# A change to a kernel

A Trainium2 kernel in raw Bass. Each change is traced through the code before it is run; then its result is given, and at the end why.

## The inputs

From the reference program:

~~~python
kernel_name = 'mk_macaron_d2_jaxref_r8_14e3b7'
~~~

The reference program's inputs, by name, type and shape:

~~~text
L0_attn_hidden_states: float32 [4, 512, 128]
L0_attn_attention_mask: float32 [4, 128]
L0_attn_rel_embeddings: float32 [64, 128]
L0_attn_Wq: float32 [128, 128]
L0_attn_bq: float32 [128]
L0_attn_Wk: float32 [128, 128]
L0_attn_bk: float32 [128]
L0_attn_Wv: float32 [128, 128]
L0_attn_bv: float32 [128]
L0_attn_Wo: float32 [128, 128]
L0_attn_bo: float32 [128]
L0_attn_ln_scale: float32 [128]
L0_attn_ln_bias: float32 [128]
L0_ffn_switch_w: float32 [128, 8]
L0_ffn_switch_b: float32 [8]
L0_ffn_w1: float32 [8, 128, 512]
L0_ffn_b1: float32 [8, 512]
L0_ffn_w2: float32 [8, 512, 128]
L0_ffn_b2: float32 [8, 128]
L1_attn_Wk: float32 [128, 128]
L1_attn_bk: float32 [128]
L1_attn_Wq: float32 [128, 128]
L1_attn_bq: float32 [128]
L1_attn_Wv: float32 [128, 128]
L1_attn_bv: float32 [128]
L1_attn_Wp: float32 [128, 128]
L1_attn_bp: float32 [128]
L1_ffn_signatures_raw: float32 [64, 128]
L1_ffn_knot_values: float32 [8]
L1_ffn_temperature: float32 [1]
L1_ffn_compress_w1: float32 [128, 32]
L1_ffn_compress_b1: float32 [32]
L1_ffn_compress_w2: float32 [32, 2]
L1_ffn_compress_b2: float32 [2]
L1_ffn_spline_w1: float32 [64, 2, 16]
L1_ffn_spline_b1: float32 [64, 16]
L1_ffn_spline_w2: float32 [64, 16, 1]
L1_ffn_spline_b2: float32 [64, 1]
L1_ffn_directions: float32 [64, 128]
L1_ffn_norm_gamma: float32 [128]
L1_ffn_norm_beta: float32 [128]
L1_ffn_output_scale: float32 [1]
~~~

## The kernel

This version passes the check below. Parts that the changes do not touch are left out, as marked.

~~~python
from contextlib import ExitStack, contextmanager
import numpy as np
import concourse.bass as bass
from concourse import mybir
F32 = mybir.dt.float32
BF16 = mybir.dt.bfloat16
I32 = mybir.dt.int32
ALU = mybir.AluOpType
ACT = mybir.ActivationFunctionType
AX = mybir.AxisListType
P = 128
B, S, D = 4, 512, 128
TILES = B * S // P
EXPERTS, FF = 8, 512
FC = FF // P
UNROLL = 8
SLOTS = TILES + EXPERTS - 1
UP_LAG, DOWN_LAG = 1, 3
AHEAD, OWNERS_AHEAD = 4, 4
ROW, XS_COLS = D + 4, D + 1
XS_PITCH = TILES * P + P
EMPTY_AT = EXPERTS * XS_PITCH
XS_ROWS = EMPTY_AT + EXPERTS * P
OWNER_BITS = 3
assert EXPERTS == 1 << OWNER_BITS
YS_ROWS = TILES * P + 2 * EXPERTS * P
FFN_LOADS = 3 + EXPERTS
SLAB_W1, SLAB_W2 = 0, FF
SLAB_B2 = SLAB_W2 + FC * D
SLAB_B1 = SLAB_B2 + D
SLAB = SLAB_B1 + FC
SIGS, CLUSTERS = 64, 8
PER = SIGS // CLUSTERS
KNOTS, GRID, COMP = 8, 16, 32
SCORES = CLUSTERS + SIGS
W1_AT, B1_AT, W2_AT, B2_AT, DIR_AT = 0, 2 * GRID, 3 * GRID, 4 * GRID, 4 * GRID + 1
PARAMS = DIR_AT + D
HEADS, DH = 16, 8
BUCKETS, MAX_REL = 32, 64
NB = S // 64
WIN = 192
GROUP = 4
GROUPS = HEADS // GROUP
T4 = S // P
def bucket(d):
    mid = BUCKETS // 2
    size = mid - 1 if -mid < d < mid else abs(d)
    if size <= mid:
        return size
    f = np.float32
    far = np.ceil(np.log(f(size) / f(mid)) / np.log(f((MAX_REL - 1) / mid)) * f(mid - 1)) + f(mid)
    return int(far) * (1 if d > 0 else -1)
def clipped(v):
    return min(max(v, 0), 2 * BUCKETS - 1)
def bucket_runs():
    pair = {d: (clipped(bucket(d) + BUCKETS), clipped(BUCKETS - bucket(-d))) for d in range(1 - S, S)}
    right = max(d for d in pair if all(pair[k] == pair[1 - S] for k in range(1 - S, d + 1)))
    left = min(d for d in pair if all(pair[k] == pair[S - 1] for k in range(d, S)))
    assert left <= 64 and right >= -64
    runs = []
    for d in range(right + 1, left):
        if runs and runs[-1][2:] == pair[d]:
            runs[-1] = (runs[-1][0], d, *pair[d])
        else:
            runs.append((d, d, *pair[d]))
    return runs, left, right, pair[S - 1], pair[1 - S]
RUNS, LEFT, RIGHT, LEFT_ROWS, RIGHT_ROWS = bucket_runs()
USED = sorted({r for run in RUNS for r in run[2:]} | set(LEFT_ROWS) | set(RIGHT_ROWS))
CUT = next(n for n in range(1, len(USED)) if USED[n] != USED[n - 1] + 1)
STRETCHES = [(USED[0], 0, CUT), (USED[CUT], CUT, len(USED) - CUT)]
NP_ = len(USED)
ROW_OF = {p: n for n, p in enumerate(USED)}
HUGE = 3.0e38
TABLE_ROWS = HEADS * NP_
FAR_PITCH = 1280
FAR_LEN = 384
MARGIN = 384
NARROW = 128
LEFT_ROW, RIGHT_ROW = ROW_OF[LEFT_ROWS[0]], ROW_OF[RIGHT_ROWS[0]]
assert LEFT_ROWS[0] == LEFT_ROWS[1] and RIGHT_ROWS[0] == RIGHT_ROWS[1]
TABLE_CHUNKS = 5
CHUNK = TABLE_ROWS // TABLE_CHUNKS
assert CHUNK * TABLE_CHUNKS == TABLE_ROWS and CHUNK % HEADS == 0 and CHUNK <= P
BATCH_CHUNKS = 2 * (TABLE_CHUNKS + 1)
EXT = TABLE_ROWS + P
NEAR_AT = {0: 0, 3: 576, 1: 896, 2: 1344}
# ... lines 87 to 92 stand in the diff
    for d0, d1, _, pk in RUNS:
        lo, hi = reach.get(pk, (WIN, 0))
        reach[pk] = (min(lo, 64 - d1), max(hi, 128 - d0))
    reach[LEFT_ROWS[1]] = (0, 128 - LEFT)
    reach[RIGHT_ROWS[1]] = (64 - RIGHT, WIN)
    starts = []
    for r in USED:
        lo, hi = reach.get(r, (0, 0))
        starts.append(next(c for c in (0, 64, 32) if hi == 0 or (lo >= c and hi <= c + NARROW)))
    groups = []
    for n, c in enumerate(starts):
        if groups and groups[-1][2] == c:
            groups[-1][1] = n + 1
        else:
            groups.append([n, n + 1, c])
    return starts, groups
NARROW_AT, NARROW_GROUPS = narrow_starts()
ROWS_CHUNK = CHUNK // HEADS
NARROW_PIECES = [[(max(n0, k * ROWS_CHUNK), min(n1, (k + 1) * ROWS_CHUNK), c) for n0, n1, c in NARROW_GROUPS
                  if n0 < (k + 1) * ROWS_CHUNK and n1 > k * ROWS_CHUNK] for k in range(TABLE_CHUNKS)]
ROW_LOADS = TABLE_CHUNKS + sum(len(p) for p in NARROW_PIECES)
def host_tables():
    p = np.arange(P)
    own = np.arange(S) // 64
    six = np.arange(6)[:, None]
    hot_low, hot_high = (own == six).astype(np.float32), (own == six + 2).astype(np.float32)
    none = np.zeros((6, S), np.float32)
    angle = np.outer(np.arange(S, dtype=np.float32), np.arange(D // 2, dtype=np.float32))[::-1].astype(np.float64)
    return {
        "own_head": (p[:, None] // DH == np.arange(HEADS)).astype(np.float32),
        "block_rows": np.stack([np.concatenate([none, none, hot_high, hot_low]),
                                np.concatenate([hot_low, hot_high, none, none])]),
        "cos_rows": np.repeat(np.cos(angle).astype(np.float32).T, 2, axis=0),
        "sin_rows": np.repeat(np.sin(angle).astype(np.float32).T, 2, axis=0) * np.where(p % 2, -1, 1).astype(np.float32)[:, None],
    }
def attention_dram(nc):
    def dram(n, shape, dt=F32):
        return nc.dram_tensor(n, shape, dt).ap()
    return {
        "stack": [dram(f"stacked_{n}", (MARGIN + B * HEADS * 32 * FAR_PITCH,)) for n in "qk"],
        "tab": [dram(f"position_{n}", (B, MARGIN + TABLE_ROWS * S + MARGIN)) for n in "qk"],
        "near": dram("near_terms", (B, P, 64, WIN)),
    }
def clear_semaphores(nc, sems):
    numbers = sorted(s.num for s in sems)
    starts = [n for n in numbers if n - 1 not in numbers]
    ends = [n + 1 for n in numbers if n + 1 not in numbers]
    with nc.Block() as block:
        @block.sync
        def _(sp):
            for first, end in zip(starts, ends):
                sp.sem_clear(range(first, end))
def constants_phase(nc, ctx, x, x_dram, xs_dram):
    def sb(n, shape, dt=F32):
        return ctx.enter_context(nc.sbuf_tensor(f"c_{n}", shape, dt))
    c = {
        "ident": sb("ident", [P, P]),
        "ones_b": sb("ones_b", [P, P], BF16),
        "earlier_b": sb("earlier_b", [P, P], BF16),
        "eps5": sb("eps5", [P, 1]),
        "eps7": sb("eps7", [P, 1]),
        "countdown8": sb("countdown8", [P, EXPERTS]),
        "tile_starts": sb("tile_starts", [P, TILES]),
        "earlier8": sb("earlier8", [P, EXPERTS, EXPERTS]),
        "slot_ids": sb("slot_ids", [P, SLOTS]),
        "segment_ids": sb("segment_ids", [P, KNOTS]),
        "expert_rows": sb("expert_rows", [P, EXPERTS]),
        "own_row": sb("own_row", [P, 1]),
        "token_ids": sb("token_ids", [P, TILES]),
        "blank": sb("blank", [P, 2 * EXPERTS, ROW]),
    }
    x_in = [ctx.enter_context(nc.semaphore(f"x_in{b}")) for b in range(B)]
    filled = ctx.enter_context(nc.semaphore("filled"))
    blank_ready = ctx.enter_context(nc.semaphore("blank_ready"))
    empty_out = ctx.enter_context(nc.semaphore("empty_out"))
    shaped = ctx.enter_context(nc.semaphore("shaped"))
    with nc.Block() as block:
        @block.sync
        def _(sp):
            for b in range(B):
# ... lines 173 to 215 left out
def ffn_phase(nc, kept, name, x, arrivals, consts, w, scratch_dram, aside=None, late=None):
    c = consts
    xs_dram, ys_dram = scratch_dram
    with ExitStack() as ctx:
        own_sems = []
        def sb(n, shape, dt=F32):
            return ctx.enter_context(nc.sbuf_tensor(f"{name}_{n}", shape, dt))
        def ps(n, shape, dt=F32):
            return ctx.enter_context(nc.psum_tensor(f"{name}_{n}", shape, dt))
        def sem(n):
            own_sems.append(ctx.enter_context(nc.semaphore(f"{name}_{n}")))
            return own_sems[-1]
        def soft_dma_sem(n):
            return kept.enter_context(nc.semaphore(f"{name}_{n}"))
# ... lines 230 to 250 left out
        first = sb("first", [P, TILES])
# ... lines 252 to 263 left out
        before = sb("before", [P, EXPERTS, EXPERTS])
# ... lines 265 to 309 left out
        def part_of(packed, at, n):
            expert = (packed & (EXPERTS - 1)).with_bounds(min_val=0, max_val=EXPERTS - 1)
            return experts[:, bass.ds(expert, 1), at:at + n].rearrange("p a k -> p (a k)")
        def load_results(queue, first, end):
            for j in range(UNROLL):
                queue.wait_ge(ys_out[j], 16 * len(range(j, SLOTS, UNROLL)))
            for b in range(first, end):
                queue.dma_start(yg[:, 4 * b:4 * b + 4, :], ys_dram[512 * b:512 * b + 512, :].rearrange("(t p) d -> p t d", p=P))\
                    .then_inc(gathered[b], 16)
        with nc.Block() as block:
            @block.sync
            def _(sp):
# ... lines 322 to 328 left out
                for dst, src in loads:
                    sp.dma_start(dst, src).then_inc(weights_in, 16)
# ... lines 331 to 345 left out
                def load_tokens(s, row):
# ... lines 347 to 352 left out
                    sp.dma_start(xs[:, j, 0:XS_COLS], xs_dram[bass.ds(row_of(row), P), :]).then_inc(xs_in[j], 16)
# ... lines 354 to 372 left out
            def _(pool):
                pool.tensor_copy(xn[:, :, D:D + 1], c["token_ids"][:, :].unsqueeze(2)).then_inc(ids_set, 1)
                pool.wait_ge(ids_set, 1)
                for t in range(TILES):
                    if t % 4 == 0:
                        pool.wait_ge(pos_ready, t // 4 + 1)
                    pool.indirect_dma_start(
                        xs_dram[:, :], bass.IndirectOffsetOnAxis(ap=pos_i[:, t:t + 1], axis=0),
                        xn[:, t, 0:XS_COLS], None).then_inc(scattered, 16)
                pool.wait_ge(blanks_ready, 1)
                for e in range(EXPERTS):
                    pool.indirect_dma_start(
                        xs_dram[:, :], bass.IndirectOffsetOnAxis(ap=blank_i[:, e:e + 1], axis=0),
                        c["blank"][:, e, 0:XS_COLS], None).then_inc(blanked[e], 16)
                for s in range(SLOTS):
                    pool.wait_ge(ys_ready, s + 1)
                    pool.indirect_dma_start(
                        ys_dram[:, :], bass.IndirectOffsetOnAxis(ap=token_i[:, s:s + 1], axis=0),
# ... lines 391 to 438 left out
            def _(dve):
# ... lines 440 to 470 left out
                def choose(g):
# ... lines 472 to 474 left out
                    done(dve.tensor_reduce(first[:, tiles], marks[:, tiles, :], AX.X, ALU.max))
                    done(dve.tensor_tensor(onehot[:, tiles, :], rev, first[:, tiles].unsqueeze(2).broadcast_to(wide), ALU.is_equal))
# ... lines 477 to 647 left out
class AttentionWeights:
    LOADS = 8
    BLOCK_STORES = 2 * B + 4
    def __init__(self, nc, ctx, name, consts, w, dram):
        self.nc, self.name, self.w, self.dram, self.ident = nc, name, w, dram, consts["ident"]
        self.own_sems = []
        def sb(n, shape):
            return ctx.enter_context(nc.sbuf_tensor(f"{name}_{n}", shape, F32))
        def sem(n):
            self.own_sems.append(ctx.enter_context(nc.semaphore(f"{name}_{n}")))
            return self.own_sems[-1]
        self.wext, self.row_bias = sb("wext", [P, 2, EXT]), sb("row_bias", [P, BATCH_CHUNKS])
# ... lines 660 to 666 left out
    def scratch(self):
        with ExitStack() as ctx:
            def sb(n, shape):
                return ctx.enter_context(self.nc.sbuf_tensor(f"{self.name}_{n}", shape, F32))
# ... lines 671 to 674 left out
            self.ps = ctx.enter_context(self.nc.psum_tensor(f"{self.name}_ps", [P, 2, S], F32))
            yield
    def load(self, sp):
        w = self.w
        for dst, src in ((self.wq, w["Wq"]), (self.wk, w["Wk"]), (self.rel, w["rel_embeddings"]), (self.own_head, w["own_head"]),
                         (self.bq, w["bq"].unsqueeze(1)), (self.bk, w["bk"].unsqueeze(1)), (self.wv, w["Wv"]),
                         (self.bv, w["bv"].unsqueeze(0).partition_broadcast(P))):
            sp.dma_start(dst[:, :], src).then_inc(self.loaded, 16)
    def store_blocks(self, sp, n):
        b, side = divmod(n, 2)
        dst = bass.AP(self.dram["stack"][side].tensor, MARGIN + (b * HEADS * 32 + 8) * FAR_PITCH,
                      [(32 * FAR_PITCH, HEADS), (FAR_PITCH, 24), (1, S)])
        src = bass.AP(self.w["block_rows"].tensor, side * 24 * S, [(0, HEADS), (S, 24), (1, S)])
        sp.dma_start(dst, src).then_inc(self.blocks_out, 16)
    def store_edges(self, sp):
        plain = self.w["block_rows"].tensor
        for side in range(2):
            for edge in (0, MARGIN + TABLE_ROWS * S):
                sp.dma_start(bass.AP(self.dram["tab"][side].tensor, edge, [(TAB_SPAN, B), (1, MARGIN)]),
                             bass.AP(plain, 0, [(0, B), (1, MARGIN)])).then_inc(self.blocks_out, 16)
    def multiply(self, pe):
# ... lines 696 to 714 left out
        for m in range(BATCH_CHUNKS):
            side, k = divmod(m, TABLE_CHUNKS + 1)
            last = pe.matmul(self.ps[:, 0, m:m + 1], self.pext[:, side, k * CHUNK:k * CHUNK + P], (self.bq, self.bk)[side][:, 0:1],
                             start=True, stop=True)
        last.then_inc(self.bias_psum, 1)
    def shape(self, dve):
        done = chain_on(dve, self.chain)
        inv = 1.0 / float(np.sqrt(np.float32(DH * 3)))
        pos, pext = self.pos, self.pext
        dve.wait_ge(self.w_turned, 1)
        dve.tensor_copy(self.turned_w[:, :], self.ps[:, 0, 0:2 * D + 2 * BUCKETS]).then_inc(self.w_ready, 1)
        dve.wait_ge(self.pos_psum, 1)
        done(dve.tensor_scalar(pos[:, :], self.ps[:, 1, 0:2 * BUCKETS], self.bk[:, 0:1], inv, ALU.add, ALU.mult))
        for p0, n0, n in STRETCHES:
            wide = (P, n, HEADS)
            last = dve.tensor_tensor(pext[:, 0, n0 * HEADS:(n0 + n) * HEADS].rearrange("p (r h) -> p r h", h=HEADS),
                                     pos[:, p0:p0 + n].unsqueeze(2).broadcast_to(wide),
                                     self.own_head[:, :].unsqueeze(1).broadcast_to(wide), ALU.mult)
        done(last)
        dve.tensor_copy(pext[:, 1, 0:TABLE_ROWS], pext[:, 0, 0:TABLE_ROWS])
        dve.tensor_scalar(pext[:, 0, TABLE_ROWS:], self.ident[:, :], inv, None, ALU.mult)
        dve.tensor_copy(pext[:, 1, TABLE_ROWS:], self.ident[:, :]).then_inc(self.pext_ready, 1)
    def copy(self, act):
        for side in range(2):
            act.wait_ge(self.wext_psum, 2 * side + 1)
            self.nc.scalar.copy(self.wext[:, side, 0:S], self.ps[:, 0, :]).then_inc(self.wext_copied, 1)
            act.wait_ge(self.wext_psum, 2 * side + 2)
            self.nc.scalar.copy(self.wext[:, side, S:], self.ps[:, 1, 0:EXT - S]).then_inc(self.wext_ready, 1)
        act.wait_ge(self.bias_psum, 1)
        self.nc.scalar.copy(self.row_bias[:, :], self.ps[:, 0, 0:BATCH_CHUNKS]).then_inc(self.wext_ready, 1)
class ClosingWeights:
    def __init__(self, nc, ctx, name, w):
        def sb(n):
            return ctx.enter_context(nc.sbuf_tensor(f"{name}_{n}", [P, D], F32))
        self.wo, self.bo, self.ln_scale, self.ln_bias = sb("wo"), sb("bo"), sb("ln_scale"), sb("ln_bias")
        self.transfers = [(self.wo, w["Wo"])] + [(dst, w[n].unsqueeze(0).partition_broadcast(P))
                                                 for dst, n in ((self.bo, "bo"), (self.ln_scale, "ln_scale"), (self.ln_bias, "ln_bias"))]
        self.loaded = ctx.enter_context(nc.semaphore(f"{name}_loaded"))
        self.shifted = ctx.enter_context(nc.semaphore(f"{name}_shifted"))
    def load(self, sp):
        for dst, src in self.transfers:
            sp.dma_start(dst[:, :], src).then_inc(self.loaded, 16)
def relative_attend(nc, kept, name, x, xn, heads_out, consts, aside, closing, dram):
    c = consts
    ident = c["ident"]
    wext, row_bias, wv, bv = aside.wext, aside.row_bias, aside.wv, aside.bv
    with ExitStack() as ctx:
        own_sems = []
        def sb(n, shape, dt=F32):
            return ctx.enter_context(nc.sbuf_tensor(f"{name}_{n}", shape, dt))
        def ps(n, shape, dt=F32):
            return ctx.enter_context(nc.psum_tensor(f"{name}_{n}", shape, dt))
        def sem(n):
            own_sems.append(ctx.enter_context(nc.semaphore(f"{name}_{n}")))
            return own_sems[-1]
        GROUPS_ALL = B * GROUPS
        QUADS = GROUPS_ALL * T4
        SLOTS_ = 6
        ROW_BUFS = 4
        EARLY = 2 * BATCH_CHUNKS
        stats, mv = sb("stats", [P, TILES, 6]), sb("mv", [P, TILES, 2])
        rstd, newton = sb("rstd", [P, TILES]), sb("newton", [P, 5, TILES])
        xnT = sb("xnT", [P, TILES, P])
        rows = sb("rows", [P, ROW_BUFS, S])
        v = sb("v", [P, TILES, HEADS, DH + 1])
        rows_q, rows_k = sb("rows_q", [P, NP_ * 64]), sb("rows_k", [P, NP_ * NARROW])
        near = sb("near", [P, 64 * WIN])
        qs, ks = sb("qs", [P, 2, S]), sb("ks", [P, 2, S])
        bias = sb("bias", [P, GROUP, BIAS_COLS])
        prob, neg_top = sb("prob", [P, SLOTS_, S]), sb("neg_top", [P, SLOTS_])
        probT = sb("probT", [P, 2, GROUP, T4, P])
        headT = sb("headT", [P, P])
        rate = sb("rate", [P, GROUP])
        ps_s = ps("ps_s", [P, GROUP, S])
        ps_t = ps("ps_t", [P, 2, T4, P])
        ps_c = ps("ps_c", [P, S])
        ps_g = ps("ps_g", [P, S])
        filled, chain = sem("filled"), sem("chain")
        var_ready, std_ready = sem("var_ready"), sem("std_ready")
        xn_ready, xT_psum, xT_ready = sem("xn_ready"), sem("xT_psum"), sem("xT_ready")
        v_psum, v_ready = sem("v_psum"), sem("v_ready")
        tab_psum, rows_ready = sem("tab_psum"), sem("rows_ready")
# ... lines 797 to 802 stand in the diff
        scores_psum, neg_ready, prob_ready, turned_psum = (
            sem("scores_psum"), sem("neg_ready"), sem("prob_ready"), sem("turned_psum"))
# ... lines 805 to 810 stand in the diff
            order = [*range(TABLE_CHUNKS), *range(TABLE_CHUNKS + 1, 2 * TABLE_CHUNKS + 1), TABLE_CHUNKS, 2 * TABLE_CHUNKS + 1]
            return order[k]
        def chunk_side(m):
            return m // (TABLE_CHUNKS + 1), m % (TABLE_CHUNKS + 1)
        def late_quad(cn):
            return cn - EARLY + 1
        def view(what, offset, *dims):
            t = what[:, :].tensor
            return bass.AP(t, offset, [(t.shape[1], P), *dims])
        def near_part(engine, q0, q1, between):
            for a in range(q0, q1, 16):
                for rows_, c0, c1 in ((LEFT_ROW, 0, a + 16 + 64 - LEFT), (RIGHT_ROW, a + 64 - RIGHT, WIN)):
                    last = engine.tensor_tensor(
                        view(near, a * WIN + c0, (WIN, 16), (1, c1 - c0)), view(rows_q, rows_ * 64 + a, (1, 16), (0, c1 - c0)),
                        view(rows_k, rows_ * NARROW + c0 - NARROW_AT[rows_], (0, 16), (1, c1 - c0)), ALU.add)
            between(last)
            for d0, d1, pq, pk in RUNS:
                at, width = q0 + 64 - d1, d1 - d0 + 1
                last = engine.tensor_tensor(
                    view(near, q0 * WIN + at, (WIN + 1, q1 - q0), (1, width)),
                    view(rows_q, ROW_OF[pq] * 64 + q0, (1, q1 - q0), (0, width)),
                    view(rows_k, ROW_OF[pk] * NARROW + at - NARROW_AT[ROW_OF[pk]], (1, q1 - q0), (1, width)), ALU.add)
            return last
        with nc.Block() as block:
            @block.sync
            def _(sp):
                span = TAB_SPAN
                def store_chunk(cn):
                    b, m = cn // BATCH_CHUNKS, chunk_of(cn % BATCH_CHUNKS)
                    side, k = chunk_side(m)
                    sp.wait_ge(rows_ready, cn + 1)
                    if k < TABLE_CHUNKS:
                        dst = bass.AP(dram["tab"][side].tensor, b * span + MARGIN + k * CHUNK * S, [(S, CHUNK), (1, S)])
                    else:
                        dst = bass.AP(dram["stack"][side].tensor, MARGIN + b * HEADS * 32 * FAR_PITCH,
                                      [(32 * FAR_PITCH, HEADS), (FAR_PITCH, DH), (1, S)])
                    sp.dma_start(dst, rows[0:chunk_rows(m), cn % ROW_BUFS, :]).then_inc(rows_out[cn % ROW_BUFS], 16)
                def wait_stored(count):
                    for k in range(ROW_BUFS):
                        sp.wait_ge(rows_out[k], 16 * len(range(k, count, ROW_BUFS)))
                def load_q_rows(b, k):
                    r = k * CHUNK // HEADS
                    sp.dma_start(view(rows_q, r * 64, (64, CHUNK // HEADS), (1, 64)),
                                 bass.AP(dram["tab"][0].tensor, b * span + MARGIN + r * HEADS * S,
                                         [(64, P), (HEADS * S, CHUNK // HEADS), (1, 64)])).then_inc(rows_in, 16)
                def load_k_rows(b, k):
                    for n0, n1, start in NARROW_PIECES[k]:
# ... lines 858 to 863 stand in the diff
                    side, row, first, suffix = ((0, LEFT_ROW, 8, True), (0, RIGHT_ROW, 14, False),
                                                (1, LEFT_ROW, 20, False), (1, RIGHT_ROW, 26, True))[part]
                    col = 128 if suffix else 64 - FAR_LEN
                    dst = bass.AP(dram["stack"][side].tensor, MARGIN + (b * HEADS * 32 + first) * FAR_PITCH + col,
                                  [(32 * FAR_PITCH, HEADS), (FAR_PITCH + 64, 6), (1, FAR_LEN)])
                    src = bass.AP(dram["tab"][side].tensor, b * span + MARGIN + row * HEADS * S + col,
                                  [(S, HEADS), (64, 6), (1, FAR_LEN)])
                    sp.dma_start(dst, src).then_inc(far_out, 16)
                def load_tiles(n):
                    for side, dst in enumerate((qs, ks)):
                        src = bass.AP(dram["stack"][side].tensor, MARGIN + n * GROUP * 32 * FAR_PITCH, [(FAR_PITCH, P), (1, S)])
                        sp.dma_start(dst[:, n % 2, :], src).then_inc(tiles_in[n % 2], 16)
                def load_bias(n, t):
                    for s in range(2):
                        src = bass.AP(dram["near"].tensor, n * GROUP * (NB * 64 * WIN) + (2 * t + s) * (64 * WIN),
                                      [(WIN, 64), (NB * 64 * WIN, GROUP), (1, WIN)])
                        at = NEAR_AT[t] + 64 * s
                        sp.dma_start(bias[64 * s:64 * s + 64, :, at:at + WIN], src).then_inc(bias_in[t], 16)
                closing.load(sp)
                def wait_chunk(cn):
                    sp.wait_ge(rows_out[cn % ROW_BUFS], 16 * (cn // ROW_BUFS + 1))
                for cn in range(2 * TABLE_CHUNKS):
                    store_chunk(cn)
                    if cn >= 3:
                        wait_chunk(cn - 2)
                        load_rows(0, cn - 3)
                wait_stored(2 * TABLE_CHUNKS)
                for m in range(2 * TABLE_CHUNKS - 3, 2 * TABLE_CHUNKS):
                    load_rows(0, m)
                sp.wait_ge(aside.blocks_out, 16 * aside.BLOCK_STORES)
                for part in range(4):
                    store_far(0, part)
                for cn in range(2 * TABLE_CHUNKS, EARLY):
                    store_chunk(cn)
                    if cn == BATCH_CHUNKS + 5:
                        wait_stored(BATCH_CHUNKS)
                        sp.wait_ge(far_out, 64)
                        load_tiles(0)
                sp.wait_ge(filled, 1)
                for n in range(GROUPS_ALL):
                    b, g = divmod(n, GROUPS)
                    if n:
                        if n >= 2:
                            sp.wait_ge(scores_psum, 16 * (n - 1))
                        if g == 0:
                            sp.wait_ge(far_out, 64 * (b + 1))
                            wait_stored(BATCH_CHUNKS * (b + 1))
                        load_tiles(n)
# ... lines 912 to 945 stand in the diff
                    steps += 1
                    last.then_inc(near_steps, 1)
# ... lines 948 to 958 stand in the diff
                pool.wait_ge(xT_psum, B)
                pool.tensor_tensor(xn[:, :, :], xn[:, :, :], closing.bo[:, :].unsqueeze(1).broadcast_to(full), ALU.add).then_inc(closing.shifted, 1)
                pool.tensor_tensor(x[:, :, :], x[:, :, :], closing.ln_bias[:, :].unsqueeze(1).broadcast_to(full), ALU.add).then_inc(closing.shifted, 1)
            @block.scalar
            def _(act):
                def root(n, a, e):
                    act.wait_ge(var_ready, n)
                    nc.scalar.activation(newton[:, 0, a:e], mv[:, a:e, 1], ACT.Sqrt, bias=c["eps5"][:, 0:1]).then_inc(std_ready, 1)
                def copy_xT(g):
                    act.wait_ge(xT_psum, g + 1)
                    nc.scalar.copy(xnT[:, 4 * g:4 * g + 4, :], ps_t[:, g % 2, :, :]).then_inc(xT_ready, 1)
                def copy_rows(cn, bank):
                    m = chunk_of(cn % BATCH_CHUNKS)
                    n = chunk_rows(m)
                    act.wait_ge(tab_psum, cn + 1)
                    if cn >= ROW_BUFS:
                        act.wait_ge(rows_out[cn % ROW_BUFS], 16 * (cn // ROW_BUFS))
                    nc.scalar.activation(rows[0:n, cn % ROW_BUFS, :], bank[0:n, :], ACT.Identity,
                                         bias=row_bias[0:n, m:m + 1]).then_inc(rows_ready, 1)
                root(1, 0, T4)
                copy_xT(0)
                act.wait_ge(aside.wext_ready, 3)
                copy_rows(0, ps_s[:, 0, :])
                root(2, T4, TILES)
                for cn in range(1, 2 * TABLE_CHUNKS):
                    copy_rows(cn, ps_s[:, cn % 4, :])
                for g in range(1, 4):
                    copy_xT(g)
                for cn in range(2 * TABLE_CHUNKS, EARLY):
                    copy_rows(cn, ps_s[:, cn % 4, :])
                def copy_turned(u):
                    act.wait_ge(turned_psum, u + 1)
                    nc.scalar.copy(probT[:, u // GROUP % 2, u % GROUP, :, :], ps_t[:, u % 2, :, :]).then_inc(copied_act, 1)
                def exp(u):
                    act.wait_ge(neg_ready, u + 1)
                    k = u % SLOTS_
                    nc.scalar.activation(prob[:, k, :], prob[:, k, :], ACT.Exp, bias=neg_top[:, k:k + 1], scale=-1.0)\
                        .then_inc(prob_ready, 1)
                def copy_heads(q):
                    act.wait_ge(weighed, q + 1)
                    if q:
                        act.wait_ge(heads_turned, q)
                    nc.scalar.copy(headT[:, :], ps_c[:, 0:P]).then_inc(headT_ready, 1)
                for q in range(QUADS + 3):
                    if 1 <= q <= QUADS:
                        copy_turned(4 * (q - 1))
                        copy_turned(4 * (q - 1) + 1)
                    if q < QUADS:
                        exp(4 * q)
                        exp(4 * q + 1)
                    if 2 <= q < QUADS + 2:
                        copy_heads(q - 2)
                    if q < QUADS:
                        exp(4 * q + 2)
                        exp(4 * q + 3)
                    cn = EARLY + q - 1
                    if EARLY <= cn < B * BATCH_CHUNKS:
                        copy_rows(cn, ps_g[:, :])
            @block.vector
            def _(dve):
                done = chain_on(dve, chain)
                def statistics(a, e):
                    for t in range(a, e):
                        last = dve.bn_stats(stats[:, t, :], x[:, t, :])
                    done(last)
                    for t in range(a, e):
                        last = dve.bn_aggr(mv[:, t, :], stats[:, t, :])
                    last.then_inc(var_ready, 1)
                def normalise(n, a, e):
                    dve.wait_ge(std_ready, n)
                    done(dve.reciprocal(rstd[:, a:e], newton[:, 0, a:e]))
                    done(dve.tensor_tensor(newton[:, 1, a:e], rstd[:, a:e], rstd[:, a:e], ALU.mult))
                    done(dve.scalar_tensor_tensor(newton[:, 2, a:e], mv[:, a:e, 1], 1e-5, newton[:, 1, a:e], ALU.add, ALU.mult))
                    done(dve.tensor_scalar(newton[:, 3, a:e], newton[:, 2, a:e], -0.5, 1.5, ALU.mult, ALU.add))
                    done(dve.tensor_tensor(newton[:, 4, a:e], rstd[:, a:e], newton[:, 3, a:e], ALU.mult))
                    for t in range(a, e):
                        dve.tensor_scalar(xn[:, t, :], x[:, t, :], mv[:, t, 0:1], newton[:, 4, t:t + 1],
                                          ALU.subtract, ALU.mult).then_inc(xn_ready, 1)
                statistics(0, T4)
                normalise(1, 0, T4)
                done(dve.memset(v[:, :, :, DH:], 1.0))
                statistics(T4, TILES)
                normalise(2, T4, TILES)
                for b in range(B):
                    dve.wait_ge(v_psum, b + 1)
                    dve.tensor_tensor(v[:, T4 * b:T4 * b + T4, :, 0:DH],
                                      (ps_c, ps_g)[b % 2][:, :].rearrange("p (t h d) -> p t h d", t=T4, h=HEADS),
                                      bv[:, :].rearrange("p (h d) -> p h d", h=HEADS).unsqueeze(1).broadcast_to((P, T4, HEADS, DH)),
# ... lines 1047 to 1050 left out
                for q0, q1 in NEAR_PIECES:
                    near_part(dve, q0, q1, between).then_inc(near_dve, 1)
# ... lines 1053 to 1055 left out
                def add_terms(u):
                    n, t, j = u // 16, u // GROUP % T4, u % GROUP
# ... lines 1058 to 1067 left out
                def close_heads(q):
                    n, t = divmod(q, T4)
# ... lines 1070 to 1085 left out
            def _(pe):
# ... lines 1087 to 1094 left out
                def row_products(cn, bank):
                    b, m = cn // BATCH_CHUNKS, chunk_of(cn % BATCH_CHUNKS)
                    side, k = chunk_side(m)
                    n = chunk_rows(m)
                    pe.matmul(bank[0:n, :], wext[:, side, k * CHUNK:k * CHUNK + n],
                              xnT[:, T4 * b:T4 * b + T4, :].rearrange("p t q -> p (t q)"), start=True, stop=True).then_inc(tab_psum, 1)
# ... lines 1101 to 1107 left out
                for cn in range(2 * TABLE_CHUNKS):
# ... lines 1109 to 1111 left out
                for cn in range(2 * TABLE_CHUNKS, BATCH_CHUNKS):
                    early(cn)
                pe.wait_ge(xT_ready, 4)
                for b in range(B):
                    if b >= 2:
                        pe.wait_ge(v_ready, b - 1)
                    for t in range(T4):
                        last = pe.matmul((ps_c, ps_g)[b % 2][:, t * P:t * P + P], xnT[:, T4 * b + t, :], wv[:, :], start=True, stop=True)
                    last.then_inc(v_psum, 1)
                for cn in range(BATCH_CHUNKS, EARLY):
# ... lines 1122 to 1124 left out
                def score(q):
                    n, t = divmod(q, T4)
# ... lines 1127 to 1134 left out
                def turn(u):
                    q, j = divmod(u, GROUP)
# ... lines 1137 to 1142 left out
                    for i in range(T4):
                        last = pe.transpose(ps_t[:, u % 2, i, :], prob[:, u % SLOTS_, i * P:(i + 1) * P], ident[:, :])
                    last.then_inc(turned_psum, 1)
                def weigh(q):
                    n, t = divmod(q, T4)
                    b, g = divmod(n, GROUPS)
# ... lines 1149 to 1152 left out
                    for i in range(T4):
                        for j in range(GROUP):
                            last = pe.matmul(ps_c[32 * j:32 * j + DH + 1, 0:P], v[:, T4 * b + i, GROUP * g + j, :],
                                             probT[:, q % 2, j, i, :], start=(i == 0), stop=(i == T4 - 1), tile_position=(0, 32 * j))
# ... lines 1157 to 1162 left out
                for q in range(QUADS + 3):
# ... lines 1164 to 1166 left out
                    if 3 <= q:
                        if EARLY <= cn < B * BATCH_CHUNKS:
# ... lines 1169 to 1179 left out
                    if EARLY <= cn < B * BATCH_CHUNKS:
# ... lines 1181 to 1186 left out
def relative_finish(nc, name, x, xn, heads, consts, closing):
    c = consts
    HALF = TILES // 2
    with ExitStack() as ctx:
        own_sems = []
        def sb(n, shape, dt=F32):
            return ctx.enter_context(nc.sbuf_tensor(f"{name}_{n}", shape, dt))
        def ps(n, shape, dt=F32):
            return ctx.enter_context(nc.psum_tensor(f"{name}_{n}", shape, dt))
        def sem(n):
            own_sems.append(ctx.enter_context(nc.semaphore(f"{name}_{n}")))
            return own_sems[-1]
# ... lines 1199 to 1207 left out
        def batch(b):
            return slice(T4 * b, T4 * b + T4)
        def half_of(h):
            return slice(HALF * h, HALF * h + HALF)
        with nc.Block() as block:
# ... lines 1213 to 1236 left out
            def _(pe):
                def turn(b):
                    if b >= 2:
                        pe.wait_ge(headsT_ready, b - 1)
                    for t in range(T4):
                        last = pe.transpose(psT[:, b % 2, t, :], heads[:, t, b * GROUPS:(b + 1) * GROUPS, :].rearrange("p g k -> p (g k)"), c["ident"][:, :])
                    last.then_inc(turned, 1)
                def project(b):
                    pe.wait_ge(headsT_ready, b + 1)
                    for t in range(T4):
                        last = pe.matmul(ps_y[:, b, t, :], headsT[:, T4 * b + t, :], closing.wo[:, :], start=True, stop=True)
# ... lines 1248 to 1258 left out
            def _(dve):
                done = chain_on(dve, chain)
                def combine(b):
                    dve.wait_ge(y_psum, b + 1)
                    done(dve.tensor_tensor(y[:, batch(b), :], ps_y[:, b, :, :], xn[:, batch(b), :], ALU.add))
                    for t in range(T4 * b, T4 * b + T4):
                        last = dve.bn_stats(stats[:, t, :], y[:, t, :])
                    done(last)
                    for t in range(T4 * b, T4 * b + T4):
# ... lines 1268 to 1299 left out
def relative_phase(nc, kept, name, x, consts, aside, w, dram):
    with ExitStack() as ctx:
        xn = ctx.enter_context(nc.sbuf_tensor(f"{name}_xn", [P, TILES, D], F32))
        heads = ctx.enter_context(nc.sbuf_tensor(f"{name}_heads", [P, T4, B * GROUPS, GROUP * DH], F32))
        closing = ClosingWeights(nc, ctx, f"{name}c", w)
        relative_attend(nc, kept, f"{name}m", x, xn, heads, consts, aside, closing, dram)
        relative_finish(nc, f"{name}f", x, xn, heads, consts, closing)
class LayerOneWeights:
    def __init__(self, nc, ctx, name, consts, spline, causal):
        self.nc, self.ident, self.segment_ids = nc, consts["ident"], consts["segment_ids"]
        self.own_sems = []
        def sb(n, shape):
            return ctx.enter_context(nc.sbuf_tensor(f"{name}_{n}", shape, F32))
        def sem(n):
            self.own_sems.append(ctx.enter_context(nc.semaphore(f"{name}_{n}")))
            return self.own_sems[-1]
# ... lines 1316 to 1355 left out
        self.loaded = ctx.enter_context(nc.semaphore(f"{name}_loaded"))
# ... lines 1357 to 1360 left out
    def scratch(self):
        with self.nc.psum_tensor("l1w_ps", [P, S], F32) as ps:
            self.ps = ps
            yield
    def load(self, sp):
        for dst, src in self.transfers:
            sp.dma_start(dst, src, allow_slow_non_contiguous=True).then_inc(self.loaded, 16)
# ... lines 1368 to 1408 left out
def spline_phase(nc, name, x, consts, lw, out=None):
    c = consts
    HALF = TILES // 2
    N = HALF * 8
    with ExitStack() as ctx:
        own_sems = []
        def sb(n, shape, dt=F32):
            return ctx.enter_context(nc.sbuf_tensor(f"{name}_{n}", shape, dt))
        def sem(n):
            own_sems.append(ctx.enter_context(nc.semaphore(f"{name}_{n}")))
            return own_sems[-1]
# ... lines 1420 to 1429 left out
        best, marks, ranked, first = sb("best", [P, HALF]), sb("marks", [P, HALF, 8]), sb("ranked", [P, HALF, 8]), sb("first", [P, HALF])
# ... lines 1431 to 1439 left out
        banks = ctx.enter_context(nc.psum_tensor(f"{name}_banks", [P, 8, 512], F32))
# ... lines 1441 to 1456 left out
        if out is not None:
            x_out = ctx.enter_context(nc.semaphore(f"{name}_x_out"))
        def half_of(h):
            return slice(HALF * h, HALF * h + HALF)
        with nc.Block() as block:
# ... lines 1462 to 1534 left out
            def _(dve):
# ... lines 1536 to 1562 left out
                def choose(n, h):
# ... lines 1564 to 1568 left out
                    done(dve.tensor_reduce(first[:, :], ranked[:, :, :], AX.X, ALU.max))
                    done(dve.tensor_tensor(chosen[:, n, half_of(h), :], rev, first[:, :].unsqueeze(2).broadcast_to(wide), ALU.is_equal))
# ... lines 1571 to 1584 left out
                def magnitude(h):
                    ts = half_of(h)
                    def part(a, n):
                        return ps_par[:, ts, a:a + n]
                    dve.wait_ge(par_psum, 4 * h + 4)
                    dve.tensor_tensor(terms[:, 0, :, :], part(W1_AT, GRID), comp[:, ts, 0:1].broadcast_to(grid), ALU.mult)
                    done(dve.tensor_tensor(terms[:, 1, :, :], part(W1_AT + GRID, GRID), comp[:, ts, 1:2].broadcast_to(grid), ALU.mult))
                    done(dve.tensor_tensor(terms[:, 2, :, :], terms[:, 0, :, :], terms[:, 1, :, :], ALU.add))
                    done(dve.tensor_tensor(terms[:, 3, :, :], terms[:, 2, :, :], part(B1_AT, GRID), ALU.add))
                    done(dve.scalar_tensor_tensor(terms[:, 4, :, :], terms[:, 3, :, :], 0.0, part(W2_AT, GRID), ALU.max, ALU.mult))
                    done(dve.tensor_reduce(mag[:, 0, ts], terms[:, 4, :, :], AX.X, ALU.add))
                    done(dve.tensor_tensor(mag[:, 1, ts].unsqueeze(2), mag[:, 0, ts].unsqueeze(2), part(B2_AT, 1), ALU.add))
# ... lines 1597 to 1721 left out
def causal_phase(nc, name, x, consts, lw):
    c = consts
    T = S // P
    with ExitStack() as ctx:
        own_sems = []
        def sb(n, shape, dt=F32):
            return ctx.enter_context(nc.sbuf_tensor(f"{name}_{n}", shape, dt))
        def ps(n, shape, dt=F32):
            return ctx.enter_context(nc.psum_tensor(f"{name}_{n}", shape, dt))
        def sem(n):
            own_sems.append(ctx.enter_context(nc.semaphore(f"{name}_{n}")))
            return own_sems[-1]
# ... lines 1734 to 1951 left out
def network(nc, inputs, out, tables):
# ... lines 1953 to 1957 left out
    with ExitStack() as ctx:
        x = ctx.enter_context(nc.sbuf_tensor("x_tokens", [P, TILES, D], F32))
        c, x_in, empty_out = constants_phase(nc, ctx, x, inputs["L0_attn_hidden_states"], sorted_tokens)
        attention_w, dram = weights("L0_attn_", "own_head", "block_rows"), attention_dram(nc)
        with ExitStack() as attention_ctx:
            aside = AttentionWeights(nc, attention_ctx, "l0w", c, attention_w, dram)
            with aside.scratch():
                ffn_phase(nc, ctx, "l0f0", x, (x_in, empty_out), c, weights("L0_ffn_"), (sorted_tokens, token_results), aside)
            relative_phase(nc, ctx, "l0a", x, c, aside, attention_w, dram)
# ... lines 1967 to 1987 left out
~~~

## The check

Each version is built for the chip and then run in the instruction-level simulator with its race detector on. The run must end, and the outputs must be finite and agree with the reference within bounds. A version can fail by a data race, a semaphore race, a deadlock, NaN or inf, wrong values, a read of memory that it has not written, or a refusal by the build. The simulator fills memory that was never written with NaN and refuses most reads of bytes that still belong to an earlier tile.

## Change 1, to the kernel above

~~~diff
--- before.py
+++ after.py
@@ -87,6 +87,11 @@
 BIAS_COLS = 1664
 FIRST_KEY = {t: NEAR_AT[t] - (2 * t - 1) * 64 for t in range(T4)}
 NEAR_PIECES = ((0, 32), (32, 64))
+LATER_PIECES = tuple((q0, q0 + 16) for q0 in range(0, 64, 16))
+ROW_STEPS = {(0, t): (1, range(t, 2 * TABLE_CHUNKS, T4)) for t in range(T4)}
+for later, n in ((2, 3), (3, 7)):
+    for k in range(4):
+        ROW_STEPS[divmod(4 * n + 3 * (later == 2) + k, T4)] = (later, range(3 * k, min(3 * k + 3, 2 * TABLE_CHUNKS)))
 TAB_SPAN = 2 * MARGIN + TABLE_ROWS * S
 def narrow_starts():
     reach = {}
@@ -797,6 +802,7 @@
         rows_out = [sem(f"rows_out{k}") for k in range(ROW_BUFS)]
         rows_in, far_out = sem("rows_in"), sem("far_out")
         near_out = kept.enter_context(nc.semaphore(f"{name}_near_out"))
+        first_heads_out = sem("first_heads_out")
         near_steps, near_dve, near_pool = sem("near_steps"), sem("near_dve"), sem("near_pool")
         tiles_in = [sem(f"tiles_in{k}") for k in range(2)]
         bias_in = [sem(f"bias_in{t}") for t in range(T4)]
@@ -805,6 +811,8 @@
         copied_act, copied_dve = sem("copied_act"), sem("copied_dve")
         weighed, headT_ready, heads_turned, rates_ready, heads_ready = (
             sem("weighed"), sem("headT_ready"), sem("heads_turned"), sem("rates_ready"), sem("heads_ready"))
+        def near_stored(batches):
+            return 16 * (len(NEAR_PIECES) + len(LATER_PIECES) * (batches - 1))
         def chunk_rows(m):
             return CHUNK if m % (TABLE_CHUNKS + 1) < TABLE_CHUNKS else P
         def chunk_of(k):
@@ -858,6 +866,11 @@
                         sp.dma_start(view(rows_k, n0 * NARROW, (NARROW, n1 - n0), (1, NARROW)),
                                      bass.AP(dram["tab"][1].tensor, b * span + MARGIN + n0 * HEADS * S + start - 64,
                                              [(64, P), (HEADS * S, n1 - n0), (1, NARROW)])).then_inc(rows_in, 16)
+                def store_first_heads(q0, q1):
+                    part, run = 64 * WIN, (q1 - q0) * WIN
+                    own = [(part, P // GROUPS), (1, run)]
+                    sp.dma_start(bass.AP(dram["near"].tensor, q0 * WIN, own), bass.AP(near[:, :].tensor, q0 * WIN, own))\
+                        .then_inc(first_heads_out, 16)
                 def load_rows(b, m):
                     (load_q_rows if m < TABLE_CHUNKS else load_k_rows)(b, m % TABLE_CHUNKS)
                 def store_far(b, part):
@@ -912,34 +925,43 @@
                     for t in range(T4):
                         if n:
                             sp.wait_ge(neg_ready, 16 * (n - 1) + 4 * (t + 1))
-                        if g == 0 and t == 0:
-                            sp.wait_ge(near_out, 16 * (len(NEAR_PIECES) + b))
+                        if n == 0 and t == 0:
+                            sp.wait_ge(near_dve, len(NEAR_PIECES))
+                            store_first_heads(*NEAR_PIECES[-1])
+                            sp.wait_ge(near_out, 16 * (len(NEAR_PIECES) - 1))
+                            sp.wait_ge(first_heads_out, 16)
+                        elif n == 1 and t == 0:
+                            sp.wait_ge(near_out, near_stored(1))
+                        elif g == 0 and t == 0:
+                            sp.wait_ge(near_out, near_stored(b + 1))
                         load_bias(n, t)
                         for cn in range(EARLY, B * BATCH_CHUNKS):
                             if n and late_quad(cn) == 4 * (n - 1) + t:
                                 store_chunk(cn)
-                        if g == 0 and b + 1 < B:
-                            if t == 0:
-                                wait_stored(BATCH_CHUNKS * (b + 1) + 2 * TABLE_CHUNKS)
-                                if b == 0:
+                        if (n, t) in ROW_STEPS:
+                            later, ms = ROW_STEPS[n, t]
+                            if ms[0] == 0:
+                                wait_stored(BATCH_CHUNKS * later + 2 * TABLE_CHUNKS)
+                                if later == 1:
                                     sp.wait_ge(near_dve, len(NEAR_PIECES))
                                 else:
-                                    sp.wait_ge(near_pool, b)
-                            for m in range(t, 2 * TABLE_CHUNKS, T4):
-                                load_rows(b + 1, m)
+                                    sp.wait_ge(near_pool, later - 1)
+                            for m in ms:
+                                load_rows(later, m)
                         if g == 1 and b + 1 < B:
                             store_far(b + 1, t)
             @block.gpsimd
             def _(pool):
-                def store_near(b, q0, q1):
-                    n = (q1 - q0) // 8
-                    dst = bass.AP(dram["near"].tensor, b * (P * 64 * WIN) + q0 * WIN, [(64 * WIN, P), (8 * WIN, n), (1, 8 * WIN)])
-                    pool.dma_start(dst, view(near, q0 * WIN, (8 * WIN, n), (1, 8 * WIN))).then_inc(near_out, 16)
+                def store_near(b, q0, q1, first=0):
+                    part = 64 * WIN
+                    own = [(part, P - first), (1, (q1 - q0) * WIN)]
+                    pool.dma_start(bass.AP(dram["near"].tensor, (b * P + first) * part + q0 * WIN, own),
+                                   bass.AP(near[:, :].tensor, first * part + q0 * WIN, own)).then_inc(near_out, 16)
                 pool.wait_ge(xn_ready, T4)
                 pool.memset(bias[:, :, :], 0.0).then_inc(filled, 1)
                 for k, (q0, q1) in enumerate(NEAR_PIECES):
                     pool.wait_ge(near_dve, k + 1)
-                    store_near(0, q0, q1)
+                    store_near(0, q0, q1, P // GROUPS if k == len(NEAR_PIECES) - 1 else 0)
                 steps = 0
                 def between(last):
                     nonlocal steps
@@ -948,11 +970,14 @@
                     pool.wait_ge(near_steps, steps)
                 for b in range(1, B):
                     pool.wait_ge(rows_in, 16 * ROW_LOADS * (b + 1))
-                    pool.wait_ge(near_out, 16 * (len(NEAR_PIECES) + b - 1))
+                    pool.wait_ge(near_out, near_stored(b))
+                    if b == 1:
+                        pool.wait_ge(first_heads_out, 16)
                     near_part(pool, 0, 64, between).then_inc(near_pool, 1)
                     pool.wait_ge(near_pool, b)
-                    store_near(b, 0, 64)
-                pool.wait_ge(near_out, 16 * (len(NEAR_PIECES) + B - 1))
+                    for k, (q0, q1) in enumerate(LATER_PIECES):
+                        store_near(b, q0, q1)
+                        pool.wait_ge(near_out, near_stored(b) + 16 * (k + 1))
                 full = (P, TILES, D)
                 pool.wait_ge(closing.loaded, 16 * len(closing.transfers))
                 pool.wait_ge(xn_ready, TILES)
~~~

### Trace

1. The hunks, in order.
 - Constants: `LATER_PIECES` (four 16-row pieces) and `ROW_STEPS` (which `(n, t)` loads which rows).
 - New semaphore `first_heads_out`, from `sem`, so it joins `own_sems`.
 - `near_stored(batches)`: expected values of `near_out`.
 - `store_first_heads`: an SP DMA from SBUF `near` to DRAM `near`, 32 partitions.
 - SP main loop: new waits before `load_bias(0, 0)`, at n = 1 and at g = 0; row loads follow `ROW_STEPS`.
 - Pool `store_near`: gains `first` and uses one contiguous run per partition; the second store of batch 0 starts at partition 32.
 - Pool batch loop: waits on `near_stored(b)` and `first_heads_out`, stores in four pieces with a wait after each; the final `near_out` wait is removed.

2. `ROW_STEPS` values. For later = 1, `(0, t)` takes `range(t, 10, 4)`: 0,4,8 / 1,5,9 / 2,6 / 3,7, all ten. For later = 2, n = 3: `12 + 3 + k` is 15..18, giving (3,3), (4,0), (4,1), (4,2) with ranges 0-2, 3-5, 6-8, 9. For later = 3, n = 7: 28..31, giving (7,0) to (7,3). No key collides, and each batch gets m = 0..9 once, so `rows_in` still rises by 16·`ROW_LOADS` per batch.

3. Could the earlier `wait_stored` wait for a store that SP has not issued? `late_quad(cn) = cn - 23`, so at (n, t) chunk `cn = 4(n-1) + t + 23` is stored, before the row loads. At (3,3) that is cn = 34, so 35 chunks are issued; the wait is for 12·2 + 10 = 34. At (7,0) it is cn = 47, so 48 are issued; the wait is for 36 + 10 = 46. Both are covered. Chunk 34 uses buffer 2, as chunk 30 does, but `copy_rows` waits on `rows_out` for chunk 30 before it refills that buffer, so the two never mix.

4. Could SP and Pool wait on each other? At (3,3) SP waits `near_pool >= 1`. Pool's batch 1 needs batch 1 rows, all issued by (0,3), then `near_out >= 32` and `first_heads_out >= 16`, both from DMAs issued at or before n = 0. At (7,0) SP waits `near_pool >= 2`; batch 2 rows are all issued by (4,2). At n = 12 SP waits `near_stored(4)`, after batch 3 rows went out at n = 7. No cycle appears. `rows_q` and `rows_k` are reloaded only after `near_dve` or `near_pool` shows their reader finished.

5. Addresses. `near` in SBUF has row 64·192 = 12288, equal to `part`. `store_first_heads(32, 64)` starts at element 6144 and covers 32 partitions by 6144 elements, with the same layout in DRAM batch 0. Pool's second store has first = 32, offset 32·12288 + 6144 and 96 partitions. Together they cover q 32..63 on all 128 partitions without overlap. Group 0 has four heads by eight blocks, which is partitions 0..31, as `load_bias(0, t)` reads. Partitions come from dim 0 alone, and a run is 24576 bytes. For later batches, `near_store` offsets `b*P*part` match the old ones.

6. Reuse of `near` in SBUF. Pool's batch 1 overwrites it after `near_out >= near_stored(1)` = 32, both Pool stores, and after `first_heads_out >= 16`, the SP store. Batch 2 waits 16·6 = 96, which counts batch 1's four pieces. The last piece of batch 3 waits 16·10 + 64 = 224 = `near_stored(4)`, replacing the removed final wait with the same total. Reuse is ordered.

7. Later-batch counts of `near_out`. Piece k waits `near_stored(b) + 16(k+1)` before the next piece is issued, so only one Pool store is in flight at each of these values. SP's `near_stored(b+1)` is the full total; the next batch's stores start only after Pool itself has seen it. Those totals cannot be met by foreign increments.

8. Batch 0 on `near_out`. Pool runs:
 `pool.wait_ge(near_dve, k + 1)` then `store_near(0, q0, q1, ...)` for k = 0 and 1.
 For k = 0 it waits `near_dve >= 1` and issues (0, 32) over 128 partitions. For k = 1 it waits `near_dve >= 2` and issues (32, 64) from partition 32. No `near_out` wait lies between the two, and both do `.then_inc(near_out, 16)`.

9. SP at n = 0, t = 0 runs `sp.wait_ge(near_dve, 2)`, `store_first_heads(32, 64)`, `sp.wait_ge(near_out, 16 * (len(NEAR_PIECES) - 1))`, which is 16, then `first_heads_out >= 16`. Which store's increments can supply that 16? SP passes `near_dve >= 2` at the point where Pool is released to issue its second store, so that store may be in flight while SP waits. The Trainium skill's DMA page states that the 16 is made of +1 writes from engines that finish independently, and that with two DMAs in flight on one semaphore a wait for the first can pass on the second's early increments. For example, 12 engines of the first and 4 of the second make 16 with a quarter of the first store outstanding.

10. Does anything else order the first store before that wait or the second store? `near_dve` counts DVE work, not DMA completion. `first_heads_out` counts the SP DMA only. Pool queue order starts DMAs but, by the same page, does not order their completion across the 16 engines. The second store's increment is likewise not ordered after SP's wait. The removed line waited 16·(2 + 0) = 32 here, the total of both stores, which no mixture could meet early. The new value 16 is an intermediate one.

11. Consequence: `load_bias(0, t)` reads DRAM rows q 0..31 of partitions 0..31, which the first store writes. If the mixed count passes, that read is unordered against the write. The wait itself is the ambiguous object, so the semaphore report comes before any data report. At n = 1 the wait is 32, the full total, and is sound.

12. Forecast: row schedule, addresses, reuse and later batches close. The fault is the wait for `near_out` at 16 while two Pool stores share that semaphore with nothing between them. It stands in the order relation on every schedule, whatever the actual timing, so a race detector is expected to report a wait that different increments can meet. The data race on DRAM `near` is its possible follow-up.

Verdict before the run: it fails with a semaphore race (chance of passing: 15 in 100).

### Result

The version failed with a semaphore race.

~~~text
SemaphoreRace: SP (I-4282) waits for semaphore $202 l0am_near_out >= 16, which can be met by Pool (I-4650) (incremented it to 16) and also by Pool (I-4652) (incremented it to 32): on hardware the wait may pass after either.
~~~

## Trying a fix

Steps 8 to 10 found this fault. I-4282 is the SP wait for `near_out` at 16; I-4650 and I-4652 are Pool's two batch 0 stores, which raise it to 16 and 32. The second store has to be ordered after the first store's completion; SP's count can then stay.

~~~diff
--- before.py
+++ after.py
@@ -962,4 +962,6 @@
                 for k, (q0, q1) in enumerate(NEAR_PIECES):
                     pool.wait_ge(near_dve, k + 1)
+                    if k:
+                        pool.wait_ge(near_out, 16 * k)
                     store_near(0, q0, q1, P // GROUPS if k == len(NEAR_PIECES) - 1 else 0)
                 steps = 0
~~~

Every increment of the second store now follows all 16 of the first, so SP's 16 can only mean the first store. Pool issued that store before its new wait, so no deadlock is added. The totals of `near_out` stay the same, and the later pieces already follow this pattern. `load_bias(0, t)` reads only partitions 0 to 31, which the second Pool store does not write. The remaining risk is a fault that the first report hid. Chance of passing: 88 in 100.

The patched version passed the check.

The run confirms that one Pool wait on `near_out` between the two batch 0 stores removes the report and adds no deadlock in the simulator; the patched version was not run on a chip. The patch cures the fault and keeps SP's early wait at 16. It gives up the overlap of the two Pool stores. A semaphore of its own for each of them, with the counts adjusted, would have kept that overlap.

## Why change 1 failed

A partial count names a DMA only if no increment outside that count can help to reach it. An increment that the wait does not count is safe when it is ordered after the wait, or after the increments that the wait counts; the second store's had neither order. Before the change SP waited for the total of both stores, which no mixture reaches early.

A chip would be exposed too, by the Trainium skill's DMA page: `load_bias(0, 0)` could read stale DRAM. Not run on a chip.

The trace in hindsight. The forecast was right. Step 9 decided it, by asking which store supplies the 16; steps 8 and 10 showed that nothing lies between the two stores. The counts hold when recounted: 34 and 46 chunks in the `wait_stored` calls against 35 and 48 issued, and 224 for the last `near_out` wait. "The same total" in step 6 holds only as all the stores: the removed wait was for 16·(2 + 3) = 80, the new one is for 224. The function that step 5 calls `near_store` is `store_near`. The possible DRAM race of step 11 follows from the same wait; the patched version removes it because SP's 16 now stands for the whole first store. The passing run supports steps 2 to 7, on `ROW_STEPS`, the partition split, the reuse of `near` and the later counts, because those lines are unchanged in the patched version.

To carry over. When a wait takes a partial count of the DMAs on one semaphore, check that the increments of every DMA that it does not count are ordered after the wait or after the increments that it counts. Where they are not, make one of these orders hold, for example by issuing the later DMA after the earlier one's full count; or wait for the total; or, as the DMA page has it, use one semaphore per in-flight DMA.
